# A change to a kernel

A Trainium2 kernel in raw Bass. Each change is traced through the code before it is run; then its result is given, and at the end why.

## The inputs

From the reference program:

~~~python
kernel_name = 'mk_gnn_preln_d4_gnn_r32_426ea2'
~~~

The reference program's inputs, by name, type and shape:

~~~text
x: float32 [3125, 128]
src: int32 [50000]
dst: int32 [50000]
edge_attr_64: float32 [50000, 64]
L0_gnn_W: float32 [128, 128]
L0_gnn_b: float32 [128]
L0_gnn_gamma: float32 [128]
L0_gnn_beta: float32 [128]
L1_gnn_Wq: float32 [128, 128]
L1_gnn_bq: float32 [128]
L1_gnn_Wk: float32 [128, 128]
L1_gnn_bk: float32 [128]
L1_gnn_Wv: float32 [128, 128]
L1_gnn_bv: float32 [128]
L1_gnn_We: float32 [64, 128]
L1_gnn_Wskip: float32 [128, 128]
L1_gnn_bskip: float32 [128]
L1_gnn_g1: float32 [128]
L1_gnn_b1: float32 [128]
L1_gnn_g2: float32 [128]
L1_gnn_b2: float32 [128]
L1_gnn_Wf1: float32 [128, 512]
L1_gnn_bf1: float32 [512]
L1_gnn_Wf2: float32 [512, 128]
L1_gnn_bf2: float32 [128]
L2_gnn_fc1_w: float32 [384, 128]
L2_gnn_attn_l1: float32 [3, 128]
L2_gnn_attn_r1: float32 [3, 128]
L2_gnn_res1_w: float32 [384, 128]
L2_gnn_bias1: float32 [3, 128]
L2_gnn_fc2_w: float32 [128, 384]
L2_gnn_attn_l2: float32 [1, 128]
L2_gnn_attn_r2: float32 [1, 128]
L2_gnn_res2_w: float32 [128, 384]
L2_gnn_bias2: float32 [1, 128]
L3_gnn_Wl0: float32 [128, 128]
L3_gnn_Wr0: float32 [128, 128]
L3_gnn_b0: float32 [128]
L3_gnn_g0: float32 [128]
L3_gnn_be0: float32 [128]
L3_gnn_rm0: float32 [128]
L3_gnn_rv0: float32 [128]
L3_gnn_Wl1: float32 [128, 128]
L3_gnn_Wr1: float32 [128, 128]
L3_gnn_b1: float32 [128]
L3_gnn_g1: float32 [128]
L3_gnn_be1: float32 [128]
L3_gnn_rm1: float32 [128]
L3_gnn_rv1: float32 [128]
~~~

## The kernel

This version passes the check below. Parts that the changes do not touch are left out, as marked.

~~~python
from contextlib import ExitStack
import concourse.bass as bass
import numpy as np
from concourse import mybir
F32 = mybir.dt.float32
BF16 = mybir.dt.bfloat16
I32 = mybir.dt.int32
ALU = mybir.AluOpType
ACT = mybir.ActivationFunctionType
AX_X = mybir.AxisListType.X
P = 128
N, E, D, ED = 3125, 50000, 128, 64
NT = -(-N // P)
NP = NT * P
TURN = 4
TURNS = [(t, min(t + TURN, NT)) for t in range(0, NT, TURN)]
NJ = len(TURNS)
GC = 4
NG = -(-E // (P * GC))
CH = NG * GC
EP = CH * P
QA = 4
CQ = CH // QA
H1, C1 = 8, 16
H2 = 3
FF = 4 * D
BIG = 1.0e30
EPS = 1e-5
BANK = 512
# ... lines 30 to 32 left out
DG = 4
NGRP = -(-N // DG)
STEPS = CH + NGRP - 2
HALF = NGRP // 2
KEYS = NT * DG
BATCH = 8
NB = -(-STEPS // BATCH)
PER = P // BATCH
NC = -(-STEPS // P)
LAST = P // DG
UNITS = (NC - 1) * DG + 1
assert STEPS - (NC - 1) * P <= LAST and NB * BATCH - (NC - 1) * P <= LAST
SPAN = [(max(0, c * P - (CH - 2)), min(NGRP, (c + 1) * P)) for c in range(NC)]
# ... lines 46 to 52 left out
PIECES = NT // HI
# ... lines 54 to 63 stand in the diff
assert NG % 2 == 0 and CH % QA == 0 and CQ <= P
# ... lines 65 to 68 left out
        self.sem = sem
        self.base = {p: n * i for i, p in enumerate(passes)}
    def at(self, p, i, back=0):
        return self.base[p] + i - back + 1
# ... lines 73 to 75 left out
        self.base, self.total = {}, [0] * len(sems)
# ... lines 77 to 82 left out
    def at(self, p, g, before=0):
        return (g // self.ring + 1 - before) * self.each + self.base[p][g % self.ring]
class Steps:
    def __init__(self, names, base, turns=1):
        assert len(set(names)) == len(names), names
        self.base, self.n = base, len(names)
        self.index = {name: i for i, name in enumerate(names)}
        self.end = base + turns * self.n
    def at(self, name, turn=0):
        return self.base + self.index[name] + turn * self.n
# ... lines 93 to 98 left out
class Order:
    def __init__(self, sem):
        self.sem, self.n, self.place, self.seq = sem, 0, {}, {}
    def lay(self, stage, *names, apart=()):
        self.seq[stage] = []
# ... lines 104 to 110 left out
    def at(self, stage, name, j=NJ - 1):
        return self.place[stage, name, j]
def in_turns(order, stage, **steps):
    assert set(steps) == {name for name, _ in order.seq[stage]}, (stage, set(steps))
    for name, j in order.seq[stage]:
        steps[name](j)
def gnn_stack_kernel(nc, out, x, src, dst, edge_attr_64, **w):
    ctx = ExitStack()
    with ctx:
        def sb(name, shape, dt=F32):
            return ctx.enter_context(nc.sbuf_tensor(name, shape, dt))
        def sem(name):
            return ctx.enter_context(nc.semaphore(name))
# ... lines 124 to 139 left out
        ident = sb("ident", [P, P])
# ... lines 141 to 145 left out
        src_i = sb("src_i", [P, CH], I32)
# ... lines 147 to 149 left out
        first_i = sb("first_i", [CQ, QA], I32)
# ... lines 151 to 158 stand in the diff
        tot = sb("tot", [P, NT])
# ... lines 160 to 191 left out
        h_sb = sb("h_sb", [P, NT, D])
# ... lines 193 to 202 left out
        step_f = sb("step_f", [P, 3, NC])
        grp_row = sb("grp_row", [P, max(b - a for a, b in SPAN)])
        er_all = {"gat1": sb("er_all1", [P, NT, H2]), "gat2": sb("er_all2", [P, NT, 2])}
        def carve(t, items, start=0):
# ... lines 207 to 215 left out
        arena = sb("arena", [P, 29476])
        agg, scratch = arena[:, 0:10264], arena[:, 10264:21096]
        def place(at, parts, *dims):
            n = int(np.prod(dims))
            letters = "abcd"[:len(dims)]
            return arena[0:parts, at:at + n].rearrange(f"p ({' '.join(letters)}) -> p {' '.join(letters)}",
                                                       **dict(zip(letters, dims)))
# ... lines 223 to 264 left out
        xs0 = carve(arena, {"xs": (P, (NT, XW), BF16)}, adj_v)["xs"]
        vrow_at = adj_v + NT * XW // 2
        hn = carve(arena, {"hn": (P, (NT, D), F32)}, vrow_at)["hn"]
# ... lines 268 to 272 left out
        es, ed, key_i, lo_s = (early_steps[k] for k in ("es", "ed", "key_i", "lo_s"))
# ... lines 274 to 279 left out
        iota_rep, lo_t, key_t, hot_e, hot_k, dst_row = (
# ... lines 281 to 287 stand in the diff
        ring = carve(arena, {"ring": (P, (RING, HI * DG * P), BF16)}, ring_at)["ring"]
# ... lines 289 to 298 left out
        sel_of = {"gcn": sel_early, "sage1": sel_late, "sage2": sel_late}
# ... lines 300 to 309 stand in the diff
        logit = sb("logit", [P, 2, PB * H1])
# ... lines 311 to 316 left out
        by_node = carve(scratch, {k: (P, (NP,), F32) for k in ("nodes", "held", "run")})
        nodes, held, run = (by_node[k] for k in ("nodes", "held", "run"))
        ps = ctx.enter_context(nc.psum_tensor("ps", [P, 8 * BANK], F32))
        def bank(b, n=1):
            return ps[:, b * BANK:(b + n) * BANK]
        s_setup = sem("s_setup")
        s_load = sem("s_load")
# ... lines 324 to 332 stand in the diff
        wp = tuple(WEIGHTED)
        rows_in = RingSignal([sem(f"rows_in{i}") for i in range(RB)], wp, GC)
        starts_in = RingSignal([sem(f"starts_in{i}") for i in range(4)], ("attn",))
        attr_in = RingSignal([sem(f"attr_in{i}") for i in range(4)], ("attn",))
# ... lines 337 to 346 left out
        key_math = sem("key_math")
        step_keys = sem("step_keys")
        keys_ps = sem("keys_ps")
        keys_t = sem("keys_t")
# ... lines 351 to 381 left out
        col_ps, col_ex, col_done, col_back, col_out = (sem(f"col_{k}") for k in ("ps", "ex", "done", "back", "out"))
        s_fill = sem("s_fill")
        FILLS = 16 * 4
        ZERO_PARTS = 28
        ZEROS = 16 * (ZERO_PARTS + 1 + 1)
        s_sort_dve, s_sort_pool, s_sort_dma = sem("s_sort_dve"), sem("s_sort_pool"), sem("s_sort_dma")
        s_gather = sem("s_gather")
# ... lines 389 to 396 stand in the diff
                  ("bnb", 2), ("agb", 2), ("tab", 4), ("skp", 4), ("rsb", 2), ("nmb", 2))
# ... lines 398 to 429 left out
        def own_chain(name, names):
            return Steps(names, 0), sem(name)
# ... lines 432 to 438 stand in the diff
        in_c, s_in = own_chain("s_in", ["ps", "by_dl", "tiny", "read", "cum_ps", "tot", "cum", "max", "scan", "ex", "last"])
# ... lines 440 to 448 left out
        def bc(ap, shape):
            return ap.to_broadcast(shape)
        def tiles(ap, j):
            return ap[:, TURNS[j][0]:TURNS[j][1], :]
        def count(j):
            return TURNS[j][1] - TURNS[j][0]
        def part(ap, t):
# ... lines 456 to 461 stand in the diff
            return agg[:, 0:NT * width(p)].rearrange("p (t c) -> p t c", t=NT)
# ... lines 463 to 483 left out
        def _(sp):
            loads = [0]
            def load(dst_ap, src_ap):
                sp.dma_start(dst_ap, src_ap).then_inc(s_load, 16)
                loads[0] += 16
# ... lines 489 to 491 left out
            def edges(o, n):
                sp.dma_start(o, n).then_inc(s_edge_r, 16)
# ... lines 494 to 496 left out
            edges(dst_r[:, 0:3, :], by_row(dst[0:3 * CQ * P], 3))
# ... lines 498 to 503 stand in the diff
            listed(esrc[0:E].rearrange("(a n) -> a n", a=16), src.rearrange("(a n) -> a n", a=16))
# ... lines 505 to 524 left out
            def fill(o, i):
# ... lines 526 to 533 left out
            weights = [(t[:, :], w[k].rearrange("(a n) -> a n", a=1).to_broadcast([P, D]))
# ... lines 535 to 568 left out
            def zeros(t, parts, at, wide):
                n = EP * t.shape[1] // P // parts
                flat = t[0:EP, :].rearrange("(b p e) c -> b p (e c)", b=parts, p=P)
                sp.dma_start(flat[at].rearrange("p (a n) -> p a n", n=wide),
                             zrow[:, 0:wide].rearrange("p (a n) -> p a n", a=1).to_broadcast([P, n // wide, wide]))\
                  .then_inc(s_zero, 16)
            sp.wait_ge(step_idx, 1)
            sp.wait_ge(s_edges, EDGES)
# ... lines 577 to 596 stand in the diff
                store_adj(kept)
# ... lines 598 to 662 left out
                store_row(node_rows(row_tab["attn"], j), tiles(tab_gcn, j)[:, :, D:3 * D])
            edge_pass("attn")
            for j in range(NJ):
                sp.wait_ge(dve_o.sem, dve_o.at("attn", "el", j))
                store_row(node_rows(row_tab["gat1"], j), tiles(tab_attn, j))
                store_row(node_rows(er_tab["gat1"], j), tiles(er_all["gat1"], j))
# ... lines 669 to 671 left out
                store_row(node_rows(row_tab["gat2"], j), tiles(tab_gat1, j))
                store_row(node_rows(er_tab["gat2"], j), tiles(er_all["gat2"], j))
# ... lines 674 to 684 left out
            for j in range(NJ):
                t0, t1 = TURNS[j]
# ... lines 687 to 694 left out
        def _(pool):
# ... lines 696 to 701 left out
# ... lines 702 to 708 stand in the diff
            g.iota(node_i[:, :], pattern=[[P, NT]], base=0, channel_multiplier=1)
# ... lines 710 to 716 left out
# ... lines 717 to 724 stand in the diff
            unsorted_pool = pool.value_load(unsorted_i[0:1, 0:1], min_val=0, max_val=EP)
            with pool.If(unsorted_pool > 0):
# ... lines 727 to 732 stand in the diff
# ... lines 733 to 735 left out
                g.iota(run[:, :].bitcast(I32), pattern=[[1, NP]], base=0, channel_multiplier=0).then_inc(s_sort_pool, 1)
# ... lines 737 to 766 left out
            pool.wait_ge(s_edges, EDGES)
            pool.wait_ge(step_idx, 1)
            for ch in range(NC):
# ... lines 770 to 772 left out
# ... lines 773 to 780 stand in the diff
                return bc(row.rearrange("p (a c) -> p a c", a=1), [P, count(j), D])
# ... lines 782 to 788 left out
                def step(j):
                    pool.wait_ge(act_o.sem, act_o.at(stage, after, j))
                    gt(tiles(y, j), tiles(y, j), fb(row, j), ALU.mult).then_inc(pool_o.sem, 1)
                return step
            def shift_rows(stage, y, after, row):
                def step(j):
                    pool.wait_ge(pool_o.sem, pool_o.at(stage, after, j))
                    gt(tiles(y, j), tiles(y, j), fb(row, j), ALU.add).then_inc(pool_o.sem, 1)
# ... lines 797 to 806 left out
                    pool.wait_ge(dve_o.sem, dve_o.at("attn", "el", j - 2))
# ... lines 808 to 838 left out
                pool.wait_ge(dve_o.sem, dve_o.at("attn", "el", j))
# ... lines 840 to 846 left out
        def _(act):
            a = nc.scalar
            def copy(o, i):
                return a.activation(o, i, ACT.Copy)
# ... lines 851 to 854 left out
            act.dma_start(dst_r[0:FULL - 3 * CQ, 3, :], by_blocks(dst[3 * CQ * P:FULL * P])).then_inc(s_edge_r, 16)
            act.dma_start(prev_r[0:FULL - 3 * CQ, 3, :], by_blocks(dst[3 * CQ * P - 1:FULL * P - 1])).then_inc(s_edge_r, 16)
# ... lines 857 to 870 stand in the diff
            act.wait_ge(s_steps, chains["prep"].at("cast"))
# ... lines 872 to 874 left out
            i.then_inc(s_ln, 1)
            act.wait_ge(s_ln, ln_c.at("neg"))
            a.activation(less, total, ACT.Copy, scale=-1.0 / D).then_inc(s_ln, 1)
# ... lines 878 to 893 left out
            with nc.allow_non_contiguous_dma(reason="the break that opens the next block"):
                act.dma_start(breaks[0:CQ - 1, P:P + 1], brk_r[1:CQ, 0, 0:1]).then_inc(s_brk, 16)
# ... lines 896 to 898 left out
            act.wait_ge(s_ln, ln_c.at("h"))
            for t in range(NT):
                i = a.activation(h_sb[:, t, :], x_sb[:, t, :], ACT.Relu, scale=rs[:, 1, t:t + 1], bias=nm[:, 1, t:t + 1])
# ... lines 902 to 916 stand in the diff
                ch, at = b // PER, b % PER * BATCH
# ... lines 918 to 925 left out
# ... lines 926 to 933 stand in the diff
                    a.activation(bn_a[:, :, :], bn_a[:, :, :], ACT.Sqrt).then_inc(s_bn, 1)
            act.wait_ge(adj_out[0], 16 * (NC // 2))
            def pick(i):
                for dl in range(DG):
                    act.wait_ge(picked, i * 2 * DG + dl + 1)
                    copy(agg_t[:, dl:HALF * DG:DG], bank(dl)[:, 0:HALF]).then_inc(agg_done, 1)
# ... lines 940 to 1008 left out
                def step(j):
                    t0, t1 = TURNS[j]
                    act.wait_ge(dve_o.sem, dve_o.at(stage, after, j))
                    a.activation(sd[:, k, t0:t1], mv[:, k, t0:t1, 1], ACT.Sqrt, bias=eps_c[:, :]).then_inc(act_o.sem, 1)
                return step
            def normed(stage, k, after, x_in, y_out, func):
                def step(j):
                    act.wait_ge(dve_o.sem, dve_o.at(stage, after, j))
                    for t in range(*TURNS[j]):
                        i = a.activation(y_out[:, t, :], x_in[:, t, :], func, scale=rs[:, k, t:t + 1], bias=nm[:, k, t:t + 1])
                    i.then_inc(act_o.sem, 1)
                return step
            def turned(stage, after, o, b):
                def step(j):
                    act.wait_ge(pe_o.sem, pe_o.at(stage, after, j))
                    copy(o(j), bank(b(j))[:, 0:count(j) * P]).then_inc(act_o.sem, 1)
# ... lines 1025 to 1044 left out
                def step(j):
                    act.wait_ge(pe_o.sem, pe_o.at("attn", f"f{o}", j))
                    a.activation(nodes_of(hid[:, o, :], j), bank(1 + o)[:, 0:count(j) * P], ACT.Gelu, bias=b_f1[:, o:o + 1])\
                        .then_inc(act_o.sem, 1)
# ... lines 1049 to 1058 left out
                act.wait_ge(pe_o.sem, pe_o.at("gat1", "tr", j))
# ... lines 1060 to 1063 left out
                    act.wait_ge(pe_o.sem, pe_o.at("gat1", "lin", j))
                    if j >= 2:
                        act.wait_ge(dve_o.sem, dve_o.at("gat1", "elu", j - 2))
# ... lines 1067 to 1074 left out
                act.wait_ge(act_o.sem, act_o.at("gat1", "neg", j))
# ... lines 1076 to 1080 left out
                def step(j):
                    act.wait_ge(after_eng.sem, after_eng.at(stage, after, j))
                    copy(xs1[:, TURNS[j][0]:TURNS[j][1], 0, :], tiles(h_sb, j)).then_inc(act_o.sem, 1)
                return step
            def middle(stage):
                def step(j):
                    act.wait_ge(dve_o.sem, dve_o.at(stage, "r1", j))
                    copy(xs1[:, TURNS[j][0]:TURNS[j][1], 1, :], tiles(part2, j)).then_inc(act_o.sem, 1)
# ... lines 1089 to 1092 left out
                def step(j):
                    act.wait_ge(pe_o.sem, pe_o.at(stage, "la", j))
                    for k, t in enumerate(range(*TURNS[j])):
                        i = a.activation(h_sb[:, t, :], part(bank(6), k), ACT.Copy, scale=cnt_r[:, t:t + 1])
                    i.then_inc(act_o.sem, 1)
# ... lines 1098 to 1106 left out
        def _(pe):
            mm = nc.tensor.matmul
# ... lines 1109 to 1147 left out
            for turn in range(HTURNS):
# ... lines 1149 to 1177 stand in the diff
                    lhs = adj[:, ch % 2, t * DG + dl, :] if ch < NC - 1 else adj_end[:, t * P:(t + 1) * P]
                    i = mm(bank(4 + n % 4)[:, 0:3 * D + 1], lhs, xs0[:, t, 0:3 * D + 1], start=t == 0, stop=t == NT - 1)
                i.then_inc(spmm_done, 1)
            pe.wait_ge(keys_t, 2)
            for b in range(NB):
# ... lines 1183 to 1185 left out
                for e in range(BATCH):
# ... lines 1187 to 1194 stand in the diff
                    if a0 < a1:
                        off = SPAN_AT[ch] - SPAN[ch][0]
                        g0 = half * HALF
                        i = mm(bank(2 + half)[0:DG, a0 - g0:a1 - g0], vdeg[:, ch, :], sel_b[:, off + a0:off + a1],
                               start=ch == DEG_FROM[half], stop=ch == DEG_TO[half], skip_group_check=True)
# ... lines 1200 to 1206 stand in the diff
                    pe.wait_ge(v_done, DEG_LATE * DG)
# ... lines 1208 to 1210 left out
            pe.wait_ge(v_done, UNITS)
# ... lines 1212 to 1256 left out
                        pe.wait_ge(dve_o.sem, dve_o.at(stage, "r2", (t1 - 1) // TURN))
# ... lines 1258 to 1388 left out
                def step(j):
                    after(j)
                    free(j)
                    for k, t in enumerate(range(*TURNS[j])):
                        i = nc.tensor.transpose(part(bank(b(j)), k), src[:, t, :], ident[:, :])
                    i.then_inc(pe_o.sem, 1)
# ... lines 1395 to 1424 left out
                def step(j):
                    of_act("attn", "yc")(j)
                    of_act("attn", f"g{o}", 1)(j)
                    mm(bank(1 + o)[:, 0:count(j) * P], w_f1[:, o * P:(o + 1) * P], nodes_of(yt_attn, j), start=True, stop=True)\
                        .then_inc(pe_o.sem, 1)
# ... lines 1430 to 1454 left out
                        i = nc.tensor.transpose(part(bank(h), k), agg_of("gat1")[:, t, h * D:(h + 1) * D], ident[:, :])
# ... lines 1456 to 1479 left out
                    def step(j):
                        after(j)
                        freed(j)
                        for k, t in enumerate(range(*TURNS[j])):
                            m = mm(part(bank(b), k), lhs(j, k, t), rhs, start=True, stop=True)
                        m.then_inc(pe_o.sem, 1)
# ... lines 1486 to 1492 left out
        def _(dve):
# ... lines 1494 to 1517 left out
            with dve.If(unsorted_dve > 0):
# ... lines 1519 to 1552 left out
                ts(rank_i[:, 1, :], rank[:, :], float(P), None, ALU.add).then_inc(s_sort_dve, 1)
                dve.wait_ge(s_sort_dve, 3 * CH + 6)
                ts(rank_i[:, 2, :], rank_i[:, 0, :], P - 1, None, ALU.bitwise_xor).then_inc(s_sort_dve, 1)
                dve.wait_ge(s_sort_dve, 3 * CH + 7)
# ... lines 1557 to 1562 stand in the diff
            v.tensor_copy(dst_f[:, :], ps[:, BANK:BANK + CH]).then_inc(s_steps, 1)
# ... lines 1564 to 1571 stand in the diff
            ts(val_i[:, :], val_i[:, :], 2, None, ALU.logical_shift_right).then_inc(step_cmp, 1)
# ... lines 1573 to 1584 left out
            v.tensor_copy(lo_f[:, :], part_i[:, 0, :]).then_inc(s_bits, 1)
            v.tensor_copy(hi_f[:, :], part_i[:, 1, :]).then_inc(s_bits, 1)
            tt(brk_r[:, :, :], dst_r[:, :, :], prev_r[:, :, :], ALU.not_equal).then_inc(s_bits, 1)
            dve.wait_ge(s_bits, bits_c.at("brk2"))
            ts(brk_r[:, :, :], brk_r[:, :, :], -BIG, None, ALU.mult).then_inc(s_bits, 1)
            def hot(turn):
                slot, at = turn % 2, turn * WIDE
# ... lines 1592 to 1598 stand in the diff
                           ALU.is_equal)
                i.then_inc(s_hot, 1)
            dve.wait_ge(s_bits, bits_c.at("brk"))
            for turn in range(HTURNS):
                hot(turn)
                if turn == HTURNS // 2:
                    dve.wait_ge(s_ln, ln_c.at("rs"))
                    v.reciprocal(rs[:, 1, :], sd[:, 1, :]).then_inc(s_ln, 1)
# ... lines 1607 to 1654 stand in the diff
            bn_pick = lambda s, i: rows[f"L3_gnn_{s}{i}"][:, :] if isinstance(s, str) else s[:, i, :]
            def bn_step(name):
                if name == "var":
                    dve.wait_ge(s_load, LOADED)
                    ts(b1c[:, 1, :], b1c[:, 0, :], -1.0, None, ALU.mult)
                    for i in range(2):
                        last = ts(bn_a[:, i, :], rows[f"L3_gnn_rv{i}"][:, :], EPS, None, ALU.add)
                else:
                    dve.wait_ge(s_bn, bn_c.at(name))
                    if name == "rs":
                        last = v.reciprocal(bn_a[:, :, :], bn_a[:, :, :])
                    else:
                        o, x0, y0, op = {"a": (bn_a, bn_a, "g", ALU.mult), "b1": (bn_b, "b", "rm", ALU.subtract),
                                         "b2": (bn_b, bn_b, bn_a, ALU.mult), "b3": (bn_b, bn_b, "be", ALU.add)}[name]
# ... lines 1669 to 1681 stand in the diff
# ... lines 1682 to 1686 left out
                tt(hot_k[:, b % 3, :, :], iota_rep[:, 0:KEYS, :],
                   bc(key.rearrange("p (a s) -> p a s", a=1), [P, KEYS, BATCH]), ALU.is_equal).then_inc(hot_done, 1)
            def same(g):
                r = g % UNROLL
                dve.wait_ge(dst_row_in.of(r), dst_row_in.at("gcn", g))
                if g >= UNROLL:
                    dve.wait_ge(same_out.of(r), same_out.at("gcn", g, 1))
                tt(same_b[:, r, :, :], dst_row[:, r, :, ::-1],
                   bc(dst_i[:, g * GC:(g + 1) * GC].rearrange("p (k c) -> p k c", c=1), [P, GC, P]), ALU.is_equal)\
                    .then_inc(same_done.sem, 1)
# ... lines 1697 to 1723 left out
            def pick(i):
# ... lines 1725 to 1748 stand in the diff
            dve.wait_ge(built, NB)
# ... lines 1750 to 1950 left out
                def step(j):
                    dve.wait_ge(dve_o.sem, dve_o.at(stage, after, j))
                    for t in range(*TURNS[j]):
                        i = v.bn_stats(bn[:, k, t, :], x_in[:, t, :])
                    i.then_inc(dve_o.sem, 1)
                return step
            def joined(stage, k, after):
                def step(j):
                    dve.wait_ge(dve_o.sem, dve_o.at(stage, after, j))
                    for t in range(*TURNS[j]):
                        i = v.bn_aggr(mv[:, k, t, :], bn[:, k, t, :])
                    i.then_inc(dve_o.sem, 1)
                return step
            def inverse(stage, k, after):
                def step(j):
                    t0, t1 = TURNS[j]
                    dve.wait_ge(act_o.sem, act_o.at(stage, after, j))
                    v.reciprocal(rs[:, k, t0:t1], sd[:, k, t0:t1]).then_inc(dve_o.sem, 1)
                return step
            def offset(stage, k, after):
                def step(j):
                    t0, t1 = TURNS[j]
                    dve.wait_ge(dve_o.sem, dve_o.at(stage, after, j))
                    stt(nm[:, k, t0:t1], mv[:, k, t0:t1, 0], -1.0, rs[:, k, t0:t1], ALU.mult, ALU.mult).then_inc(dve_o.sem, 1)
                return step
            def by_turn(after_eng, stage, after, o, a_in, b_in, op):
                def step(j):
                    dve.wait_ge(after_eng.sem, after_eng.at(stage, after, j))
                    tt(o(j), a_in(j), b_in(j), op).then_inc(dve_o.sem, 1)
# ... lines 1980 to 2021 left out
                    o = tiles(y_attn, j).rearrange("p k (h c) -> p k h c", h=heads) if p == "attn" else n
# ... lines 2023 to 2026 left out
                dve.wait_ge(pe_o.sem, pe_o.at("attn", "elr", j))
                el_v = bank(7)[:, 0:count(j) * 2 * H2].rearrange("p (k l h) -> p k l h", l=2, h=H2)
                v.tensor_copy(tiles(tab_attn, j)[:, :, D:D + H2], el_v[:, :, 0, :])
                v.tensor_copy(tiles(er_all["gat1"], j), el_v[:, :, 1, :]).then_inc(dve_o.sem, 1)
# ... lines 2031 to 2044 left out
                dve.wait_ge(act_o.sem, act_o.at("gat1", "ex", j))
# ... lines 2046 to 2053 left out
                    v.tensor_copy(er_all["gat2"][:, t, :], f[:, D:D + 2])
# ... lines 2055 to 2059 left out
                def step(j):
                    dve.wait_ge(act_o.sem, act_o.at(stage, after, j))
                    tt(tiles(part2, j), tiles(h_sb, j), xs1[:, TURNS[j][0]:TURNS[j][1], 0, :], ALU.subtract)\
                        .then_inc(dve_o.sem, 1)
                return step
            def split2(stage):
                def step(j):
                    x_j = xs1[:, TURNS[j][0]:TURNS[j][1], :, :]
                    dve.wait_ge(act_o.sem, act_o.at(stage, "mid", j))
                    tt(x_j[:, :, 2, :], tiles(part2, j), x_j[:, :, 1, :], ALU.subtract).then_inc(dve_o.sem, 1)
                return step
            in_turns(dve_o, "gat2", **weighted("gat2"),
                     yr=by_turn(dve_o, "gat2", "num", lambda j: tiles(agg_of("gat2"), j)[:, :, 0:D],
                                lambda j: tiles(agg_of("gat2"), j)[:, :, 0:D], on(h_sb), ALU.add),
                     xad=by_turn(dve_o, "gat2", "yr", on(x_sb), lambda j: tiles(agg_of("gat2"), j)[:, :, 0:D], on(x_sb), ALU.add),
# ... lines 2075 to 2119 left out
~~~

## The check

Each version is built for the chip and then run in the instruction-level simulator with its race detector on. The run must end, and the outputs must be finite and agree with the reference within bounds. A version can fail by a data race, a semaphore race, a deadlock, NaN or inf, wrong values, a read of memory that it has not written, or a refusal by the build. The simulator fills memory that was never written with NaN and refuses most reads of bytes that still belong to an earlier tile.

## Change 1, to the kernel above

~~~diff
--- before.py
+++ after.py
@@ -54,10 +54,14 @@
 XW = 3 * D + 2
 FULL = E // P
 WIDE = 2 * BATCH
-LOW = P // 2
 HTURNS = -(-CH // WIDE)
 DEG_LATE = NC - 2
 RING = 9
+SAME0 = 20
+SOON = 2
+LATE_AT = 5
+def groups_by(b):
+    return max(0, b - SAME0) * NG // (NB - SAME0)
 PIECE = [(c, t, t + HI) for c in range(NC - 1) for t in range(0, NT, HI)] + [(NC - 1, 0, 13), (NC - 1, 13, NT)]
 NPIECE = len(PIECE)
 LANDED = [max(i for i, q in enumerate(PIECE) if q[0] == c) + 1 for c in range(NC)]
@@ -151,8 +155,6 @@
         span_m = sb("span_m", [H1, 4, CH])
         spread = sb("spread", [H1, P])
         deg = sb("deg", [P, 2, NT])
-        halves = sb("halves", [LOW, P + LOW])
-        by_low = sb("by_low", [LOW, 2 * NT])
         vdeg = sb("vdeg", [P, NC, DG], BF16)
         norm = sb("norm", [P, 2, NT])
         cnt_r = sb("cnt_r", [P, NT])
@@ -281,7 +283,7 @@
             work[k] for k in ("iota_rep", "lo_t", "key_t", "hot_e", "hot_k", "dst_row"))
         block_i = dst_row[:, 0, :, :].rearrange("p k e -> p (k e)")[:, 0:CH]
         hist_at = work_at + P * BATCH // 2 + NC * P
-        hists = carve(arena, {"hot_lo": (P, (2, LOW, WIDE), BF16), "hot_hi": (P, (2, 2 * NT, WIDE), BF16)}, hist_at)
+        hists = carve(arena, {"hot_lo": (P, (2, P, WIDE), BF16), "hot_hi": (P, (2, NT, WIDE), BF16)}, hist_at)
         hot_lo, hot_hi = hists["hot_lo"], hists["hot_hi"]
         agg_t = carve(arena, {"agg_t": (P, (NP,), F32)})["agg_t"]
         ring_at = 25 * (D + 1) + 7
@@ -300,10 +302,11 @@
         xs_of = {"gcn": xs0, "sage1": xs1, "sage2": xs1}
         prep = carve(agg, {k: (CQ, (QA, P), dt) for k, dt in (("src_r", I32), ("dst_r", I32), ("prev_r", I32),
                                                               ("src_rf", F32), ("dst_rf", F32), ("brk_r", F32))}
-                     | {"dst_fl": (H1, (2, CH), F32), "part_i": (P, (2, CH), I32),
+                     | {"part_i": (P, (2, CH), I32),
                         "lo_f": (P, (CH,), BF16), "hi_f": (P, (CH,), BF16), "raw": (P, (16, D), F32)})
         src_r, dst_r, prev_r, src_rf, dst_rf, brk_r = (prep[k] for k in ("src_r", "dst_r", "prev_r", "src_rf", "dst_rf", "brk_r"))
-        dst_fl, part_i, lo_f, hi_f = (prep[k] for k in ("dst_fl", "part_i", "lo_f", "hi_f"))
+        part_i, lo_f, hi_f = (prep[k] for k in ("part_i", "lo_f", "hi_f"))
+        dst_fl = place(7100, H1, 2, CH)
         raw = prep["raw"]
         same_b = sb("same_b", [P, UNROLL, GC, P], BF16)
         z_b = sb("z_b", [P, GC, H2])
@@ -324,9 +327,10 @@
         s_store = sem("s_store")
         s_steps = sem("s_steps")
         s_edge_r, s_edges, s_x, s_wt, s_brk = (sem(f"s_{k}") for k in ("edge_r", "edges", "x", "wt", "brk"))
-        EDGE_R, EDGES, X_IN, WTS, BRKS = 16 * 11, 16 * 7, 16 * 2, 16 * 12, 16 * 4
+        EDGE_R, SRC_R, EDGES, X_IN, WTS, BRKS = 16 * 8, 16 * 3, 16 * 7, 16 * 2, 16 * 12, 16 * 4
         LOADED = 16 * (20 + 3 + 10 + 3)
-        s_small = sem("s_small")
+        s_small, s_src = sem("s_small"), sem("s_src")
+        key_late = sem("key_late")
         s_ends = sem("s_ends")
         s_hot = sem("s_hot")
         s_hist = sem("s_hist")
@@ -389,8 +393,9 @@
         agg_in = [sem(f"agg_in{j}") for j in range(NJ)]
         feat_in, feat_out = sem("feat_in"), sem("feat_out")
         pe_o, act_o, dve_o, pool_o = (Order(sem(f"node_{e}")) for e in ("pe", "act", "dve", "pool"))
+        pool_o.lay("n0", ("hn", 0), ("r1", 1))
         act_o.lay("n0", ("hi", 0), ("mid", 1))
-        dve_o.lay("n0", ("hn", 0), ("r1", 1), ("r2", 2))
+        dve_o.lay("n0", ("r2", 0))
         pe_o.lay("gcn", ("lin", 0), ("tr", 3), ("qkv", 3))
         act_o.lay("gcn", ("scl", 0), ("sda", 1), ("apa", 1), ("hc", 3), ("sdb", 2), ("apb", 2))
         dve_o.lay("gcn", ("yb", 1), ("bna", 1), ("aga", 1), ("rel", 2), ("xad", 2), ("rsa", 1), ("nma", 1),
@@ -432,7 +437,7 @@
         sort_c, s_sort = own_chain("s_sort", ["in", "hist", "pre", "pre_sb", "tot", "rank"])
         bits_c, s_bits = own_chain("s_bits", ["and", "lo", "hi", "brk", "brk2"])
         ln_c, s_ln = own_chain("s_ln", ["sum", "neg", "sq", "sd", "rs", "nm", "h"])
-        out_c, s_out = own_chain("s_out", ["read", "join", "max", "sqrt", "recip"])
+        out_c, s_out = own_chain("s_out", ["read", "max", "sqrt", "recip"])
         bnd_c, s_bnd = own_chain("s_bnd", ["ps", "sb", "link", "cont"])
         wt_c, s_wts = own_chain("s_wts", ["ps", "sb"])
         bn_c, s_bn = own_chain("s_bn", ["var", "sd", "rs", "a", "b1", "b2", "b3"])
@@ -456,6 +461,8 @@
             return ap[:, t * P:(t + 1) * P]
         def split_of(j, s):
             return xs0[:, TURNS[j][0]:TURNS[j][1], s * D:(s + 1) * D]
+        def split_at(b):
+            return [q for k, q in enumerate(act_o.seq["n0"]) if LATE_AT + 1 + k * 2 // 3 == b]
         def nodes_of(ap, j):
             return ap[..., TURNS[j][0] * P:TURNS[j][1] * P]
         def agg_of(p):
@@ -498,6 +505,7 @@
             edges(prev_r[:, 1:3, :], by_row(dst[CQ * P - 1:3 * CQ * P - 1], 2))
             edges(prev_r[1:CQ, 0, :], row_of_blocks(dst[P - 1:CQ * P - 1]))
             edges(prev_r[0:1, 0, 1:P], dst[0:P - 1].rearrange("(t e) -> t e", t=1))
+            sp.wait_ge(s_edge_r, EDGE_R)
             def listed(o, i):
                 sp.dma_start(o, i).then_inc(s_edges, 16)
             listed(edst[P:P + E].rearrange("(a n) -> a n", a=16), dst.rearrange("(a n) -> a n", a=16))
@@ -577,20 +585,20 @@
             sp.wait_ge(s_steps, chains["prep"].end)
             for g in range(UNROLL):
                 load_dst_row(g)
+            with nc.allow_non_contiguous_dma(reason="biases as columns"):
+                for o, i in weights:
+                    load(o, i)
             kept = 0
             for g in range(NG):
                 store_same(g)
                 if g + UNROLL < NG:
                     load_dst_row(g + UNROLL)
-                if g < len(weights):
-                    with nc.allow_non_contiguous_dma(reason="biases as columns"):
-                        load(*weights[g])
-                elif g % 2 == 0 and g // 2 - 18 < ZERO_PARTS:
-                    zeros(starts["attn"], ZERO_PARTS, g // 2 - 18, 256)
-                elif g in (93, 95):
-                    p = ("gat1", "gat2")[(g - 93) // 2]
+                if g >= 10 and g % 2 == 0 and g // 2 - 5 < ZERO_PARTS:
+                    zeros(starts["attn"], ZERO_PARTS, g // 2 - 5, 256)
+                elif g in (71, 73):
+                    p = ("gat1", "gat2")[(g - 71) // 2]
                     zeros(starts[p], 1, 0, 392)
-                if kept < NC - 1 and g == ((kept + 1) * PER + 3) * 2 // 3:
+                if kept < NC - 1 and g == groups_by((kept + 1) * PER + 3):
                     store_adj(kept)
                     kept += 1
             while kept < NC:
@@ -702,7 +710,6 @@
             g.memset(deg[:, :, :], 0.0)
             g.memset(ntmp[:, 8, :], -BIG)
             g.memset(upper[:, :], 1.0)
-            g.memset(halves[:, :], 0.0)
             g.memset(eps_c[:, :], EPS)
             g.memset(pad_i[:, 0:1], -1)
             g.memset(pad_i[:, 1:2], NP - 1).then_inc(s_setup, 1)
@@ -717,8 +724,6 @@
             pool.wait_ge(s_steps, c.at("pads"))
             g.affine_select(out=ident[:, :], in_=ident[:, :], compare_op=ALU.not_equal, fill=1.0, base=0,
                             pattern=[[-1, P]], channel_multiplier=1)
-            g.affine_select(out=halves[:, :], in_=halves[:, :], compare_op=ALU.not_equal, fill=1.0, base=LOW,
-                            pattern=[[-1, P + LOW]], channel_multiplier=1)
             g.affine_select(out=upper[:, :], in_=upper[:, :], compare_op=ALU.is_ge, fill=0.0, base=0,
                             pattern=[[1, P]], channel_multiplier=-1).then_inc(s_steps, 1)
             pool.wait_ge(s_steps, c.at("sort_pool"))
@@ -727,6 +732,7 @@
                 pool.wait_ge(s_fill, FILLS)
                 pool.wait_ge(s_edges, EDGES)
                 pool.wait_ge(s_edge_r, EDGE_R)
+                pool.wait_ge(s_src, SRC_R)
                 full = E // P * P
                 pool.dma_start(attr_given[0:E, :], edge_attr_64).then_inc(s_sort_dma, 16)
                 pool.dma_start(attr_given[E:E + P, :], zrow[:, 0:ED]).then_inc(s_sort_dma, 16)
@@ -773,8 +779,20 @@
                 g.indirect_dma_start(out=ed[:, ch, :], out_offset=None, in_=edst.rearrange("(b e) -> b e", e=P),
                                      in_offset=bass.IndirectOffsetOnAxis(ap=step_i[:, 2, ch:ch + 1], axis=0))\
                  .then_inc(step_edges, 16)
-            g.memset(xs0[:, :, 3 * D:XW], 1.0).then_inc(s_small, 1)
+            g.memset(xs0[:, :, 3 * D:XW], 1.0)
             gt = g.tensor_tensor
+            def by_node(j):
+                if j == 0:
+                    pool.wait_ge(s_ln, ln_c.end)
+                    pool.wait_ge(s_out, out_c.end)
+                    pool.wait_ge(keys_ps, 4)
+                t0, t1 = TURNS[j]
+                gt(tiles(hn, j), tiles(h_sb, j),
+                   bc(norm[:, 0, t0:t1].rearrange("p (k c) -> p k c", c=1), [P, count(j), D]), ALU.mult).then_inc(pool_o.sem, 1)
+            def rest(j):
+                pool.wait_ge(act_o.sem, act_o.at("n0", "hi", j))
+                gt(tiles(hn, j), tiles(hn, j), split_of(j, 0), ALU.subtract).then_inc(pool_o.sem, 1)
+            in_turns(pool_o, "n0", hn=by_node, r1=rest)
             pool.wait_ge(s_load, LOADED)
             pool.wait_ge(s_zero, ZEROS)
             def fb(row, j):
@@ -857,14 +875,14 @@
             act.dma_start(dst_r[FULL - 3 * CQ:FULL - 3 * CQ + 1, 3, 0:tail], one_row(dst[FULL * P:E])).then_inc(s_edge_r, 16)
             act.dma_start(prev_r[FULL - 3 * CQ:FULL - 3 * CQ + 1, 3, 0:tail + 1], one_row(dst[FULL * P - 1:E]))\
                .then_inc(s_edge_r, 16)
-            act.dma_start(src_r[:, 0:3, :], src[0:3 * CQ * P].rearrange("(a t e) -> t a e", a=3, e=P)).then_inc(s_edge_r, 16)
+            act.wait_ge(s_edge_r, EDGE_R)
+            act.dma_start(src_r[:, 0:3, :], src[0:3 * CQ * P].rearrange("(a t e) -> t a e", a=3, e=P)).then_inc(s_src, 16)
             act.dma_start(src_r[0:FULL - 3 * CQ, 3, :], src[3 * CQ * P:FULL * P].rearrange("(t e) -> t e", e=P))\
-               .then_inc(s_edge_r, 16)
+               .then_inc(s_src, 16)
             act.dma_start(src_r[FULL - 3 * CQ:FULL - 3 * CQ + 1, 3, 0:tail], src[FULL * P:E].rearrange("(t e) -> t e", t=1))\
-               .then_inc(s_edge_r, 16)
+               .then_inc(s_src, 16)
             full = N // P * P
             act.wait_ge(s_setup, 1)
-            act.wait_ge(s_edge_r, EDGE_R)
             act.dma_start(x_sb[:, 0:NT - 1, :], x[0:full, :].rearrange("(t p) n -> p t n", p=P)).then_inc(s_x, 16)
             act.dma_start(x_sb[0:N - full, NT - 1, :], x[full:N, :]).then_inc(s_x, 16)
             act.wait_ge(s_x, X_IN)
@@ -902,15 +920,17 @@
             i.then_inc(s_ln, 1)
             act.wait_ge(s_out, out_c.at("sqrt"))
             a.activation(norm[:, 0, :], norm[:, 0, :], ACT.Sqrt).then_inc(s_out, 1)
-            act.wait_ge(keys_ps, 1)
-            copy(lo_t[:, :, :].rearrange("p c s -> p (c s)"), ps[:, 0:NC * P]).then_inc(keys_t, 1)
-            act.wait_ge(keys_ps, 2)
-            copy(key_t[:, :, :].rearrange("p c s -> p (c s)"), ps[:, 3 * BANK:3 * BANK + NC * P]).then_inc(keys_t, 1)
+            def keys_copied(c0, c1, lo_bank, key_bank):
+                for k, (tile, b) in enumerate(((lo_t, lo_bank), (key_t, key_bank))):
+                    act.wait_ge(keys_ps, (1 if c0 == 0 else 3) + k)
+                    copy(tile[:, c0:c1, :].rearrange("p c s -> p (c s)"), ps[:, b * BANK:b * BANK + (c1 - c0) * P])\
+                        .then_inc(keys_t, 1)
+            keys_copied(0, SOON, 0, 1)
             def hi(j):
-                act.wait_ge(dve_o.sem, dve_o.at("n0", "hn", j))
+                act.wait_ge(pool_o.sem, pool_o.at("n0", "hn", j))
                 copy(split_of(j, 0), tiles(hn, j)).then_inc(act_o.sem, 1)
             def mid(j):
-                act.wait_ge(dve_o.sem, dve_o.at("n0", "r1", j))
+                act.wait_ge(pool_o.sem, pool_o.at("n0", "r1", j))
                 copy(split_of(j, 1), tiles(hn, j)).then_inc(act_o.sem, 1)
             act.wait_ge(s_brk, BRKS)
             for b in range(NB):
@@ -926,8 +946,9 @@
                 copy(o.rearrange("p k (s e) -> p k s e", s=2),
                      bank(b % 2 * 2, 2).rearrange("p (s c) -> p s c", s=2)[:, :, 0:BATCH // 2 * KEYS]
                      .rearrange("p s (e k) -> p k s e", k=KEYS)).then_inc(adj_done, 1)
-                if b < len(act_o.seq["n0"]):
-                    step, j = act_o.seq["n0"][b]
+                if b == LATE_AT:
+                    keys_copied(SOON, NC, 4, 6)
+                for step, j in split_at(b):
                     (hi if step == "hi" else mid)(j)
                 if b == NB // 2:
                     act.wait_ge(s_bn, bn_c.at("sd"))
@@ -1149,29 +1170,24 @@
                 slot, n = turn % 2, min(WIDE, CH - turn * WIDE)
                 pe.wait_ge(s_hot, turn + 1)
                 for k in range(n):
-                    i = mm(bank(7)[0:LOW, 0:2 * NT], hot_lo[:, slot, :, k], hot_hi[:, slot, :, k],
+                    i = mm(bank(7)[:, 0:NT], hot_lo[:, slot, :, k], hot_hi[:, slot, :, k],
                            start=turn == 0 and k == 0, stop=turn == HTURNS - 1 and k == n - 1, skip_group_check=True)
                 i.then_inc(s_hist, 1)
-            pe.wait_ge(s_out, out_c.at("join"))
-            for half in range(2):
-                i = mm(bank(6)[:, 448:448 + NT], halves[:, (1 - half) * LOW:(1 - half) * LOW + P], by_low[:, half:2 * NT:2],
-                       start=half == 0, stop=half == 1)
-            i.then_inc(s_out, 1)
             pe.wait_ge(s_wts, wt_c.end)
             pe.wait_ge(step_keys, 1)
-            for ch in range(NC):
-                i = nc.tensor.transpose(ps[:, ch * P:(ch + 1) * P], lo_s[:, ch, :], ident[:, :])
-            i.then_inc(keys_ps, 1)
-            for ch in range(NC):
-                i = nc.tensor.transpose(ps[:, 3 * BANK + ch * P:3 * BANK + (ch + 1) * P], key_i[:, ch, :].bitcast(F32),
-                                        ident[:, :])
-            i.then_inc(keys_ps, 1)
+            def keys_of(c0, c1, lo_bank, key_bank):
+                for tile, b in ((lo_s, lo_bank), (key_i, key_bank)):
+                    for ch in range(c0, c1):
+                        at = b * BANK + (ch - c0) * P
+                        i = nc.tensor.transpose(ps[:, at:at + P], tile[:, ch, :].bitcast(F32) if tile is key_i else tile[:, ch, :],
+                                                ident[:, :])
+                    i.then_inc(keys_ps, 1)
+            keys_of(0, SOON, 0, 1)
             def spmm(ch, dl):
                 n = ch * DG + dl
                 pe.wait_ge(adj_done, min(NB, (ch + 1) * PER))
                 if n == 0:
                     pe.wait_ge(dve_o.sem, dve_o.at("n0", "r2"))
-                    pe.wait_ge(s_small, 2)
                 if n >= 4:
                     pe.wait_ge(v_done, n - 3)
                 for t in range(NT):
@@ -1187,8 +1203,13 @@
                     at = (b % 2 * 2 + e // 4) * BANK + e % 4 * KEYS
                     i = mm(ps[:, at:at + KEYS], hot_e[:, b % 3, :, e], hot_k[:, b % 3, :, e], start=True, stop=True)
                 i.then_inc(built, 1)
-                if b >= PER and b % 4 == 3:
-                    spmm(b // PER - 1, b % PER // 4)
+                if b == LATE_AT:
+                    pe.wait_ge(step_keys, 2)
+                    keys_of(SOON, NC, 4, 6)
+                if b >= PER + 5 and b % 4 == 1:
+                    if b == PER + 5:
+                        pe.wait_ge(keys_t, 4)
+                    spmm((b - PER - 5) // PER, (b - PER - 5) % PER // 4)
             def degrees(ch):
                 for half in range(2):
                     a0, a1 = max(SPAN[ch][0], half * HALF), min(SPAN[ch][1], (half + 1) * HALF)
@@ -1200,7 +1221,7 @@
                 return i
             DEG_FROM = [min(c for c in range(NC) if SPAN[c][0] < (h + 1) * HALF and SPAN[c][1] > h * HALF) for h in range(2)]
             DEG_TO = [max(c for c in range(NC) if SPAN[c][0] < (h + 1) * HALF and SPAN[c][1] > h * HALF) for h in range(2)]
-            for n in range((NB // PER - 1) * DG + NB % PER // 4, UNITS):
+            for n in range((NB - PER - 2) // 4, UNITS):
                 if n == UNITS - 1:
                     pe.wait_ge(sel_done, 1)
                     pe.wait_ge(adj_done, NB)
@@ -1557,6 +1578,7 @@
                 dve.sem_inc(s_sort, 1)
             dve.sem_inc(s_steps, 1)
             dve.wait_ge(s_steps, c.at("cast"))
+            dve.wait_ge(s_src, SRC_R)
             v.tensor_copy(src_rf[:, :, ::-1], src_r[:, :, :])
             v.tensor_copy(dst_rf[:, :, ::-1], dst_r[:, :, :]).then_inc(s_steps, 1)
             dve.wait_ge(s_steps, c.at("cols_i"))
@@ -1564,8 +1586,8 @@
             v.tensor_copy(src_i[:, :], ps[:, 0:CH])
             v.tensor_copy(dst_i[:, :], ps[:, BANK:BANK + CH]).then_inc(s_small, 1)
             dve.wait_ge(s_small, 1)
-            ts(part_i[:, 0, :], src_i[:, :], LOW - 1, None, ALU.bitwise_and)
-            ts(part_i[:, 1, :], src_i[:, :], 6, None, ALU.logical_shift_right).then_inc(s_bits, 1)
+            ts(part_i[:, 0, :], src_i[:, :], P - 1, None, ALU.bitwise_and)
+            ts(part_i[:, 1, :], src_i[:, :], 7, None, ALU.logical_shift_right).then_inc(s_bits, 1)
             dve.wait_ge(last_ps, 1)
             v.tensor_copy(val_i[:, :], ps[:, 2 * BANK:2 * BANK + CH]).then_inc(step_cmp, 1)
             dve.wait_ge(step_cmp, 1)
@@ -1592,7 +1614,7 @@
                 r = min(WIDE, CH - at) // BATCH
                 if turn >= 2:
                     dve.wait_ge(s_hist, turn - 1)
-                for o, parts, k in ((hot_lo, LOW, lo_f), (hot_hi, 2 * NT, hi_f)):
+                for o, parts, k in ((hot_lo, P, lo_f), (hot_hi, NT, hi_f)):
                     i = tt(o[:, slot, :, 0:r * BATCH].rearrange("p i (a k) -> p i a k", a=r),
                            bc(iota_rep[:, 0:parts, :].rearrange("p i (a k) -> p i a k", a=1), [P, parts, r, BATCH]),
                            bc(k[:, at:at + r * BATCH].rearrange("p (i a k) -> p i a k", i=1, a=r), [P, parts, r, BATCH]),
@@ -1607,48 +1629,42 @@
                     dve.wait_ge(s_ln, ln_c.at("nm"))
                     tt(nm[:, 1, :], nm[:, 0, :], rs[:, 1, :], ALU.mult).then_inc(s_ln, 1)
             dve.wait_ge(s_hist, HTURNS)
-            v.tensor_copy(by_low[:, :], bank(7)[0:LOW, 0:2 * NT]).then_inc(s_out, 1)
+            v.tensor_copy(deg[:, 0, :], bank(7)[:, 0:NT]).then_inc(s_out, 1)
+            dve.wait_ge(s_out, out_c.at("max"))
+            ts(norm[:, 0, :], deg[:, 0, :], 1.0, None, ALU.max).then_inc(s_out, 1)
+            def key_steps(c0, c1, done, last):
+                def at(t):
+                    return t[:, c0:c1, :]
+                def first():
+                    ts(at(lo_s).bitcast(I32), at(es), P - 1, None, ALU.bitwise_and)
+                    ts(at(key_i), at(es), 7, 2, ALU.logical_shift_right, ALU.logical_shift_left).then_inc(done, 1)
+                def second():
+                    dve.wait_ge(done, 1)
+                    v.tensor_copy(at(lo_s), at(lo_s).bitcast(I32))
+                    ts(at(es), at(ed), DG - 1, None, ALU.bitwise_and).then_inc(done, 1)
+                def third():
+                    dve.wait_ge(done, 2)
+                    tt(at(key_i), at(key_i), at(es), ALU.bitwise_or)
+                    ts(at(ed), at(ed), 2, None, ALU.logical_shift_right).then_inc(done, 1)
+                def fourth():
+                    dve.wait_ge(done, 3)
+                    tt(at(es).bitcast(F32), at(ed),
+                       bc(step_f[:, 2, c0:c1].rearrange("p (c a) -> p c a", a=1), [P, c1 - c0, P]), ALU.not_equal).then_inc(done, 1)
+                def fifth():
+                    dve.wait_ge(done, 4)
+                    stt(at(key_i).bitcast(F32), at(es).bitcast(F32), 512.0, at(key_i), ALU.mult, ALU.add).then_inc(last, 1)
+                return first, second, third, fourth, fifth
             dve.wait_ge(step_edges, 16 * 2 * NC)
-            ts(lo_s[:, :, :].bitcast(I32), es[:, :, :], P - 1, None, ALU.bitwise_and)
-            dve.wait_ge(s_out, out_c.at("max"))
-            ts(norm[:, 0, :], bank(6)[:, 448:448 + NT], 1.0, None, ALU.max).then_inc(s_out, 1)
-            ts(key_i[:, :, :], es[:, :, :], 7, 2, ALU.logical_shift_right, ALU.logical_shift_left).then_inc(key_math, 1)
-            dve.wait_ge(key_math, 1)
-            v.tensor_copy(lo_s[:, :, :], lo_s[:, :, :].bitcast(I32))
-            ts(es[:, :, :], ed[:, :, :], DG - 1, None, ALU.bitwise_and).then_inc(key_math, 1)
-            dve.wait_ge(key_math, 2)
-            tt(key_i[:, :, :], key_i[:, :, :], es[:, :, :], ALU.bitwise_or)
-            ts(ed[:, :, :], ed[:, :, :], 2, None, ALU.logical_shift_right).then_inc(key_math, 1)
-            dve.wait_ge(key_math, 3)
-            tt(es[:, :, :].bitcast(F32), ed[:, :, :],
-               bc(step_f[:, 2, :].rearrange("p (c a) -> p c a", a=1), [P, NC, P]), ALU.not_equal).then_inc(key_math, 1)
-            dve.wait_ge(key_math, 4)
-            stt(key_i[:, :, :].bitcast(F32), es[:, :, :].bitcast(F32), 512.0, key_i[:, :, :], ALU.mult, ALU.add)\
-                .then_inc(step_keys, 1)
+            for part_of in key_steps(0, SOON, key_math, step_keys):
+                part_of()
             dve.wait_ge(s_out, out_c.at("recip"))
             v.reciprocal(norm[:, 0, :], norm[:, 0, :]).then_inc(s_out, 1)
             dve.wait_ge(s_bnd, bnd_c.at("sb"))
             v.tensor_copy(first_i[:, :], bank(6)[0:CQ, 400:400 + QA])
             v.tensor_copy(dst_fl[:, 0, :], bank(6)[0:H1, 0:CH])
             v.tensor_copy(dst_fl[:, 1, :], bank(7)[0:H1, 64:64 + CH]).then_inc(s_bnd, 1)
-            dve.wait_ge(s_bnd, bnd_c.at("link"))
-            tt(span_m[:, 1, 1:CH], dst_fl[:, 0, 1:CH], dst_fl[:, 1, 0:CH - 1], ALU.is_equal)
-            tt(span_m[:, 0, :], dst_fl[:, 0, :], dst_fl[:, 1, :], ALU.is_equal).then_inc(s_bnd, 1)
-            dve.wait_ge(s_bnd, bnd_c.at("cont"))
-            tt(span_m[:, 0, :], span_m[:, 0, :], span_m[:, 1, :], ALU.mult).then_inc(s_bnd, 1)
             n = lambda i: ntmp[:, i, :]
             ni = lambda i: ntmp_i[:, i, :]
-            def by_node(j):
-                if j == 0:
-                    dve.wait_ge(s_ln, ln_c.end)
-                    dve.wait_ge(s_out, out_c.end)
-                    dve.wait_ge(keys_ps, 2)
-                t0, t1 = TURNS[j]
-                tt(tiles(hn, j), tiles(h_sb, j),
-                   bc(norm[:, 0, t0:t1].rearrange("p (k c) -> p k c", c=1), [P, count(j), D]), ALU.mult).then_inc(dve_o.sem, 1)
-            def rest(j):
-                dve.wait_ge(act_o.sem, act_o.at("n0", "hi", j))
-                tt(tiles(hn, j), tiles(hn, j), split_of(j, 0), ALU.subtract).then_inc(dve_o.sem, 1)
             def lowest(j):
                 dve.wait_ge(act_o.sem, act_o.at("n0", "mid", j))
                 tt(split_of(j, 2), tiles(hn, j), split_of(j, 1), ALU.subtract).then_inc(dve_o.sem, 1)
@@ -1669,13 +1685,29 @@
                         for i in range(2):
                             last = tt(o[:, i, :], bn_pick(x0, i), bn_pick(y0, i), op)
                 last.then_inc(s_bn, 1)
-            split = [({"hn": by_node, "r1": rest, "r2": lowest}[name], j) for name, j in dve_o.seq["n0"]]
-            in_loop = {b: [] for b in range(NB)}
-            for k, step in enumerate(split[2:]):
-                in_loop[2 + k * 16 // (len(split) - 2)].append(step)
-            in_loop[NB // 2 - 4].append((bn_step, "var"))
+            def spans(k):
+                if k == 0:
+                    dve.wait_ge(s_bnd, bnd_c.at("link"))
+                    tt(span_m[:, 1, 1:CH], dst_fl[:, 0, 1:CH], dst_fl[:, 1, 0:CH - 1], ALU.is_equal)
+                    tt(span_m[:, 0, :], dst_fl[:, 0, :], dst_fl[:, 1, :], ALU.is_equal).then_inc(s_bnd, 1)
+                    dve.wait_ge(s_bnd, bnd_c.at("cont"))
+                    tt(span_m[:, 0, :], span_m[:, 0, :], span_m[:, 1, :], ALU.mult).then_inc(s_bnd, 1)
+                else:
+                    dve.wait_ge(s_bnd, bnd_c.end)
+                    ts(span_m[:, 2:4, :], span_m[:, 0:2, :], -1.0, BIG, ALU.add, ALU.mult)
+                    v.tensor_copy(spread[:, :].rearrange("h (g c) -> h g c", c=C1),
+                                  bc(ident[0:H1, 0:H1].rearrange("h (g c) -> h g c", c=1), [H1, H1, C1]))
+                    for ch in range(NC):
+                        i = ts(step_f[:, 1, ch:ch + 1], step_f[:, 2, ch:ch + 1], float(-SPAN[ch][0]), None, ALU.add)
+                    i.then_inc(key_math, 1)
+            in_loop = {b + 1 + j // (NJ - 1): (lowest, j) for b in range(NB) for step, j in split_at(b) if step == "mid"}
+            assert len(in_loop) == NJ
+            for k, part_of in enumerate(key_steps(SOON, NC, key_late, step_keys)):
+                in_loop[k] = (lambda part_of: part_of(), part_of)
+            in_loop[LATE_AT], in_loop[LATE_AT + 1] = (spans, 0), (spans, 1)
+            in_loop[NB // 2 - 4] = (bn_step, "var")
             for k, name in enumerate(("rs", "a", "b1", "b2", "b3")):
-                in_loop[NB // 2 + 4 + 2 * k].append((bn_step, name))
+                in_loop[NB // 2 + 4 + 2 * k] = (bn_step, name)
             def hot_steps(b):
                 if b >= 3:
                     dve.wait_ge(built, b - 2)
@@ -1725,24 +1757,18 @@
                 for dl in range(DG):
                     dve.wait_ge(picked, i * 2 * DG + DG + dl + 1)
                     v.tensor_copy(agg_t[:, HALF * DG + dl:NGRP * DG:DG], bank(4 + dl)[:, 0:HALF]).then_inc(agg_done, 1)
-            dve.wait_ge(s_bnd, bnd_c.end)
-            ts(span_m[:, 2:4, :], span_m[:, 0:2, :], -1.0, BIG, ALU.add, ALU.mult)
-            v.tensor_copy(spread[:, :].rearrange("h (g c) -> h g c", c=C1),
-                          bc(ident[0:H1, 0:H1].rearrange("h (g c) -> h g c", c=1), [H1, H1, C1]))
-            for ch in range(NC):
-                i = ts(step_f[:, 1, ch:ch + 1], step_f[:, 2, ch:ch + 1], float(-SPAN[ch][0]), None, ALU.add)
-            i.then_inc(key_math, 1)
-            for step, k in split[0:2]:
-                step(k)
             dve.wait_ge(keys_t, 2)
             done = 0
             for b in range(NB):
+                if b == SOON * PER:
+                    dve.wait_ge(keys_t, 4)
                 hot_steps(b)
-                for step, k in in_loop[b]:
+                if b in in_loop:
+                    step, k = in_loop[b]
                     step(k)
-                if b % 3 != 2:
-                    same(b // 3 * 2 + b % 3)
-                if b >= PER + 5 and b % 4 == 1:
+                for g in range(groups_by(b), groups_by(b + 1)):
+                    same(g)
+                if b >= PER + 7 and b % 4 == 3:
                     v_row(done)
                     done += 1
             dve.wait_ge(key_math, 5)
~~~

### Trace

1. Hunks in order.
   - Constants: `LOW` goes. `SAME0=20, SOON=2, LATE_AT=5, groups_by` arrive.
   - `halves`, `by_low` go. `hot_lo` becomes (2,128,16) and `hot_hi` (2,25,16).
   - `dst_fl` moves to arena floats 7100..7883 on 8 partitions.
   - `EDGE_R` falls from 11 to 8 DMAs. `s_src` (3 DMAs) and `key_late` are new.
   - `n0` steps `hn`, `r1` move from Vector to Pool. `out_c` loses `join`. `split_at` is new.
   - SP: an `EDGE_R` wait, all weights first, retimed `zeros` and `store_adj`.
   - ACT: src loads signal `s_src`, keys are copied in two parts.
   - PE: histogram in `bank(7)[:, 0:NT]`, keys in banks 0, 1 then 4..7, `spmm` two batches later.
   - DVE: `key_steps` in two parts, `spans`, new `in_loop`, `same` and `v_row` retimed.

2. Sizes: NT=25, NJ=7, CH=392, NG=98, NGRP=782, STEPS=1172, NB=147, PER=16, NC=10, UNITS=37. `groups_by(147)` = 127*98//127 = 98, and neighbouring values differ by at most 1. All 98 `same` groups are therefore issued, the first at b=21.

3. Histogram. lo = src & 127, hi = src >> 7, so `bank(7)[lo, hi]` is the count of node hi*128+lo, the [P, NT] layout of `norm`. Pad node 3199 gives 127 and 24, exact in BF16. The output is 25 columns in one bank. `tensor_copy(deg[:,0,:], ...)` waits `s_hist` HTURNS. The increments are read, max, sqrt, recip = 4, and `out_c.at("max")` = 1 is met by that copy.

4. Does the larger `hot_lo` reach `dst_row`, which SP loads meanwhile? Old floats were 1024+800=1824, new 2048+400=2448. `hist_at` lies 512+1280 floats past `work_at`, which fits BF16 `iota_rep`, `lo_t`, `key_t`. The three-slot `hot_e` and `hot_k` then give 1536+1200=2736 before `dst_row`. The carve itself is left out, but on these shapes 2448 stays below 2736.

5. Edge loads. SP issues `dst_r`, two `prev_r` pieces and the single row: 4. ACT issues four more. That is 8, and the three `src_r` loads make the old 11. The first printed reader, `tensor_copy(src_rf...)`, has `dve.wait_ge(s_src, SRC_R)` before it, and the Pool sort branch has `pool.wait_ge(s_src, SRC_R)`. ACT's loads do not wait on SP's new wait, so no ring forms.

6. Keys, first part. DVE raises `key_math` to 4 and `step_keys` to 1. PE transposes chunks 0, 1 into banks 0 and 1, giving `keys_ps` 1, 2. ACT copies and raises `keys_t` to 2. PE then waits `keys_t, 2` before batch 0 reuses bank 0. PE's removed `join` wait is covered by `step_keys`, raised by DVE after it.

7. Keys, late part. The five steps run at b=0..4 on `key_late` 1..4, then `step_keys` 2. PE at b=5 writes 8 chunks = 1024 columns: banks 4, 5 and 6, 7. Each transpose stays in one bank. DVE read banks 6 and 7 for `first_i` and `dst_fl` before its loop, and `step_keys` 2 follows in DVE order. Batches use banks 0..3, so ACT's late copy meets no PE write in 4..7 until `spmm`, guarded by `keys_t, 4` at b=21. DVE needs chunk 2 at b=32 and waits `keys_t, 4` exactly there.

8. Ticks. `key_math` gets its fifth increment in `spans(1)`, before the final wait for 5. `s_bnd`: ps 1, sb 2, link 3, cont 4, and `spans` waits 2, 3 and end 4.

9. Pool steps. `by_node(0)` waits `s_ln`, `s_out` and `keys_ps, 4`, so `hn` is written only after all reads of the early key tiles. Pool goes hn0, hn1, r1_0. r1_0 waits ACT hi_0, and ACT's mid_0 waits r1_0. ACT starts these at b=6, after its b=5 key copy, and PE reaches `keys_ps` 4 at b=5 with no need of them. No cycle. Pool touches only SBUF. The xs0 memset lost its increment, yet PE waits r2, which follows mid, r1 and hn, all signalled behind the memset on Pool.

10. `in_loop`. `split_at` puts the 14 entries at b = 6 + k*2//3. With hi before mid in each turn, mids fall on 7, 8, 10, 11, 12, 14, 14, and the keys become 8, 9, 11, 12, 13, 15, 16: seven distinct. With mid first they are 7, 9, 10, 11, 13, 14, 16, also distinct. Neither meets 0..6, 69 or 77..85. Vector reaches r2 at 16, before PE's `spmm(0,0)` at 21.

11. Does the later `spmm` jam the two `adj` slots? Chunk 0 runs at b=21, 25, 29, 33, and ACT overwrites its slot from b=32. If ACT stalls there until the fourth unit, PE must still reach b=33. Its banks were last used by batch 31, which ACT has finished. The wait lines are left out, but two-deep banks need no more than that. DVE at b=33 needs `built` 31. This holds for every chunk, since each shifts by 16.

12. Unit n at PE b=21+4n needs `v_done` n-3, given by DVE at b=4n+7. The loop issues b=21..145 = 32 units, and `(147-18)//4` = 32 continues correctly. DVE issues 31 rows in the loop and the counter `done` stands at 31; the lines that use it afterwards are left out.

13. SP. `store_adj(0)` falls at g=0 (DVE b=21), `store_adj(1)` at g=11 (b=35), `store_adj(2)` at g=23 (b=51). Slots are rewritten at 32, 48, 64, so each store comes in time. kept=8 gives g=98 and falls to the `while`. Zero pieces at even g 10..64 are 28, plus 71 and 73, total 30, equal to `ZEROS`. The weights now load before `store_same(0)`; their destination declarations are left out.

14. `dst_fl` lives until b=5. `prep` now ends at 3072+784+392+2048=6296, below 7100. A chunk of `adj` is 100*128 BF16 = 6400 floats. If `adj` starts the arena (line left out), 7100 is in slot 1, first written at b=16, after `spans(0)`. This fits the choice of address. The place of the early key tiles is also left out; the `keys_ps` wait before `hn` suggests they lie under `hn`, away from slot 0.

15. Nothing printed fails. The riskiest new access is the late read of `dst_fl` and of the late key tiles while `adj` and the hot tiles are being written. Vector order puts the `dst_fl` reads before hot step 6, and `pool.wait_ge(keys_ps, 4)` closes the `hn` side. The forecast is that the version passes, with the unseen arena offsets as the remaining doubt.

Verdict before the run: it passes the check (chance of passing: 77 in 100).

### Result

The version passed the check. It also gave the right result on a Trainium2 chip.

## Why change 1 passed

A near version deadlocked:

~~~text
DeadlockException: Deadlock detected!
simulate(): machine quiescent with 31 timeline(s) still parked — deadlock:
  core 0 I-12432: parked on SemWait { wait: SyncWait { sync_type: semaphore, id: 158, ant_name: Some("hot_done"), wait_mode: sem_ge_imm, wait_value: Some(15), wait_reg: None }, receive_overhead_ns: 12 }
  core 0 I-126: parked on SemWait { wait: SyncWait { sync_type: semaphore, id: 149, ant_name: Some("same_done"), wait_mode: sem_ge_imm, wait_value: Some(1), wait_reg: None }, receive_overhead_ns: 0 }
[cut]
~~~

From that version to this one:

~~~diff
--- before.py
+++ after.py
@@ -462,4 +462,6 @@
         def split_of(j, s):
             return xs0[:, TURNS[j][0]:TURNS[j][1], s * D:(s + 1) * D]
+        def split_at(b):
+            return [q for k, q in enumerate(act_o.seq["n0"]) if LATE_AT + 1 + k * 2 // 3 == b]
         def nodes_of(ap, j):
             return ap[..., TURNS[j][0] * P:TURNS[j][1] * P]
@@ -947,6 +949,5 @@
                 if b == LATE_AT:
                     keys_copied(SOON, NC, 4, 6)
-                if 0 <= b - LATE_AT - 1 < len(act_o.seq["n0"]):
-                    step, j = act_o.seq["n0"][b - LATE_AT - 1]
+                for step, j in split_at(b):
                     (hi if step == "hi" else mid)(j)
                 if b == NB // 2:
@@ -1700,5 +1701,6 @@
                         i = ts(step_f[:, 1, ch:ch + 1], step_f[:, 2, ch:ch + 1], float(-SPAN[ch][0]), None, ALU.add)
                     i.then_inc(key_math, 1)
-            in_loop = {LATE_AT + 4 + 3 * j // 2: (lowest, j) for j in range(NJ)}
+            in_loop = {b + 1 + j // (NJ - 1): (lowest, j) for b in range(NB) for step, j in split_at(b) if step == "mid"}
+            assert len(in_loop) == NJ
             for k, part_of in enumerate(key_steps(SOON, NC, key_late, step_keys)):
                 in_loop[k] = (lambda part_of: part_of(), part_of)
~~~

The easiest place to break is the Vector/Scalar handshake in the batch loop. `lowest(j)` waits for `mid` of turn j, which Scalar runs only after its copy of some batch b. That copy needs the batch's matmuls, and so Vector's `hot_steps(b)`. The rule comes from the code: the Vector iteration holding `lowest(j)` must not precede Scalar's batch for `mid(j)`.

In the near version mids sit at b = 8, 10, 12, 14, 16, 18, 19, and `LATE_AT + 4 + 3 * j // 2` gives 9, 10, 12, 13, 15, 16, 18. At j=3 Vector waits in iteration 13 for a mid Scalar reaches after batch 14. Vector has issued batches 0 to 13, so with one `hot_done` increment per batch, 15 is never reached. That is the message's `wait_value: Some(15)`, likely PE's wait for batch 14. `same_done` 1 fits as a consequence: the first `same` is at b=21.

The passing version puts mids at 7, 8, 10, 11, 12, 14, 14 and derives Vector's places from them with `b + 1 + j // (NJ - 1)`: 8, 9, 11, 12, 13, 15, 16. Each is later than its mid, and `assert len(in_loop) == NJ` guards against two sharing an iteration.

The trace in hindsight. Step 10 came nearest: it lists the mids and, one or two batches later, the Vector keys. It tests them for collisions, never for whether Vector waits on a mid that needs a later `hot_steps`. Step 9's "No cycle" covers Pool, Scalar and PE, not that ring. Step 15 named `dst_fl` and the late key tiles instead as the riskiest access.

Steps 4, 11, 12, 13 and 14 lean on left-out lines, and step 14 on a guessed arena start. The pass settles in the simulator that those places do not overlap harmfully; the chip's right result agrees. Step 10 left the order of hi and mid open; the near message's 15 fits hi first, since mid first would stop at 18.

To carry over. When steps of two engines are placed by separate index formulas in a shared batch loop, tabulate both for every turn and check that no wait sits ahead of work of its own engine that its signaller needs, such as Vector's `hot_steps` here.
